# A change to a kernel

A Trainium2 kernel in raw Bass. Each change is traced through the code before it is run; then its result is given, and at the end why.

## The inputs

From the reference program:

~~~python
kernel_name = 'mk_sandwich_d1_jaxref_r4_ac2704'
_drawn_inputs = setup_inputs
def setup_inputs(seed: int=0):
    np.random.seed(seed)
    _w = jnp.asarray
    def _L0_attn_setup():
        import jax, jax.numpy as jnp
        import numpy as np
        DIM = 256
        HEADS = 16
        EPS = 1e-12
        key = jax.random.key(seed)
        ks = jax.random.split(key, 6)
        b, n, dim, h = (2, 512, DIM, HEADS)
        x = jax.random.normal(ks[0], (b, n, dim), dtype=jnp.float32)
        w_qkv = jax.random.normal(ks[1], (3 * dim, dim), dtype=jnp.float32) / np.sqrt(dim)
        w_out = jax.random.normal(ks[2], (dim, dim), dtype=jnp.float32) / np.sqrt(dim)
        b_out = jax.random.normal(ks[3], (dim,), dtype=jnp.float32) * 0.02
        norm_g = jnp.ones((1, h, 1, 1), dtype=jnp.float32)
        norm_b = jnp.zeros((1, h, 1, 1), dtype=jnp.float32)
        return {'x': x, 'w_qkv': w_qkv, 'w_out': w_out, 'b_out': b_out, 'norm_g': norm_g, 'norm_b': norm_b}
    _L0_attn_in = _L0_attn_setup()
    def _L0_ffn_setup():
        import jax, jax.numpy as jnp
        import numpy as np
        B, SEQ, DIM = (2, 1024, 256)
        E, S = (8, 128)
        HID = 4 * DIM
        SCALE = DIM ** 0.5
        def rmsnorm(x, gamma):
            n = jnp.linalg.norm(x, axis=-1, keepdims=True)
            return x / jnp.maximum(n, 1e-12) * SCALE * gamma
        key = jax.random.key(seed)
        ks = jax.random.split(key, 4)
        w_init = lambda k, shape: jax.random.normal(k, shape, dtype=jnp.float32) * 0.02
        return {'x': jax.random.normal(ks[0], (B, SEQ, DIM), dtype=jnp.float32), 'norm_gamma': jnp.ones((DIM,), jnp.float32), 'slot_norm_gamma': jnp.ones((DIM,), jnp.float32), 'slot_embeds': jax.random.normal(ks[1], (E, S, DIM), dtype=jnp.float32), 'w1': w_init(ks[2], (E, DIM, HID)), 'b1': jnp.zeros((E, HID), jnp.float32), 'w2': w_init(ks[3], (E, HID, DIM)), 'b2': jnp.zeros((E, DIM), jnp.float32)}
    _L0_ffn_in = _L0_ffn_setup()
    _d = {'L0_attn_x': _L0_attn_in['x'], 'L0_attn_w_qkv': _L0_attn_in['w_qkv'], 'L0_attn_w_out': _L0_attn_in['w_out'], 'L0_attn_b_out': _L0_attn_in['b_out'], 'L0_attn_norm_g': _L0_attn_in['norm_g'], 'L0_attn_norm_b': _L0_attn_in['norm_b'], 'L0_ffn_norm_gamma': _L0_ffn_in['norm_gamma'], 'L0_ffn_slot_norm_gamma': _L0_ffn_in['slot_norm_gamma'], 'L0_ffn_slot_embeds': _L0_ffn_in['slot_embeds'], 'L0_ffn_w1': _L0_ffn_in['w1'], 'L0_ffn_b1': _L0_ffn_in['b1'], 'L0_ffn_w2': _L0_ffn_in['w2'], 'L0_ffn_b2': _L0_ffn_in['b2']}
    _x0 = _d['L0_attn_x']
    _d['L0_attn_x'] = jax.random.normal(jax.random.fold_in(jax.random.key(seed), 1), (8, 512, 256), dtype=_x0.dtype)
    del _x0
    return _d
def setup_inputs(seed=0):
    import zlib
    import numpy as np
    out = dict(_drawn_inputs(seed))
    spreads = {'L0_attn_norm_g': (1.0, 0.2),
     'L0_attn_norm_b': (0.0, 0.1),
     'L0_ffn_norm_gamma': (1.0, 0.2),
     'L0_ffn_slot_norm_gamma': (1.0, 0.2),
     'L0_ffn_b1': (0.0, 0.1),
     'L0_ffn_b2': (0.0, 0.1)}
    factors = {'L0_attn_b_out': 4.533}
    for name, (base, spread) in spreads.items():
        noise = np.random.default_rng([zlib.crc32(name.encode()), seed]).standard_normal(out[name].shape)
        drawn = base * np.exp(spread * noise) if base else spread * noise
        out[name] = jnp.asarray(drawn.astype(out[name].dtype))
    for name, factor in factors.items():
        out[name] = (out[name] * factor).astype(out[name].dtype)
    return out
~~~

## The kernel

This version passes the check below. Parts that the changes do not touch are left out, as marked.

~~~python
from contextlib import ExitStack
import concourse.bass as bass
from concourse import mybir
from concourse.bass import ds
F32 = mybir.dt.float32
F32R = mybir.dt.float32r
ALU = mybir.AluOpType
ACT = mybir.ActivationFunctionType
AX = mybir.AxisListType
def attention_then_soft_moe(nc, x, wqkv_t, wout_t, bout, norm_g, norm_b, gamma, slot_gamma,
                            slots_in, w1, b1, w2, b2, identity, head_mask, head_pick, out):
    P = 128
    B, N, D = x.shape
    E, _, HID = w1.shape
    S = slots_in.shape[1]
    NT = N // P
    KD = D // P
    KH = HID // P
    HALVES = 2
    EH = E // HALVES
    BH = B // HALVES
    HALF = BH * S
    DZ = D + 2
    HPT = head_pick.shape[1]
# ... lines 25 to 28 left out
    GROUPS = KH // 2
# ... lines 30 to 42 left out
    with ExitStack() as ctx:
# ... lines 44 to 56 left out
        w2_mean = sb("w2_mean", [P, KH])
# ... lines 58 to 61 left out
        b1_sb = sb("b1_sb", [P, E * KH])
# ... lines 63 to 69 left out
        w2_raw = stage[:, KD * HID:].rearrange("p (k d) -> p k d", k=KH)
        both = ctx.enter_context(ExitStack())
# ... lines 72 to 84 left out
        with ExitStack() as scope:
            sb = sb_in(scope)
            at = 0
            def of_stage(*dims):
                nonlocal at
                size = dims[0] * dims[1]
                at += size
                return stage[:, at - size:at].rearrange("p (a b) -> p a b", a=dims[0])
# ... lines 93 to 147 left out
        with ExitStack() as scope:
# ... lines 149 to 152 left out
            w2_r = sb("w2_r", [P, 2, KH, D], F32R)
# ... lines 154 to 156 left out
            sl_sum = sb("sl_sum", [P, 4, HALF])
# ... lines 158 to 174 left out
        bank = [ctx.enter_context(nc.psum_tensor(f"bank{i}", [P, 512], F32)) for i in range(8)]
# ... lines 176 to 287 left out
        sl_split = sem("sl_split")
        h_in_psum = sem("h_in_psum")
        h_act = sem("h_act")
        h_hi = sem("h_hi")
        h_split = sem("h_split")
        eo_steps = sem("eo_steps")
        w1_summed = sem("w1_summed")
        sl_summed = sem("sl_summed")
# ... lines 296 to 306 left out
        w2_summed = sem("w2_summed")
        w2_centred = sem("w2_centred")
        b2_summed = sem("b2_summed")
        b2_centred = sem("b2_centred")
        mix_squared = sem("mix_squared")
        mix_rooted = sem("mix_rooted")
        mix_inverted = sem("mix_inverted")
        out_ready = sem("out_ready")
        end_mixed = sem("end_mixed")
        end_squared = sem("end_squared")
        end_rooted = sem("end_rooted")
        end_inverted = sem("end_inverted")
        end_ready = sem("end_ready")
        end_stored = sem("end_stored")
        N_CONSTS = 7
        N_BIAS = 2
        N_WARM = 11
        PAIRS = B // 2
        FIRST_SUM_AT, FIRST_MEAN_AT = (5, 6), 7
        FIRST_BIAS_AT = 8
        SECOND_SHIFT = [[], [0], [1, 2], [3], [4, 5], [6], [7], []]
        SECOND_EXP = [[], [0], [1], [2, 3], [4], [5], [6], [7]]
        BEGUN = 3
# ... lines 330 to 336 stand in the diff
            eng.wait_ge(snT_ready, KD * HALVES)
        def last_front_finished(eng):
            eng.wait_ge(heads_in_psum, B)
            eng.wait_ge(xn_split, B)
        def symmetric(b):
            return not isinstance(b, int) or b >= THIRD
        def sums_through(b, odd, it):
            if isinstance(b, int):
                return b + 1 if b < 2 else 2 + (b - 1) // 2
            return it + 3
        def is_batch(b, n):
            return isinstance(b, int) and b == n
        def xnT_bank(b, k):
            return bank[6 + k] if is_batch(b, 1) else bank[k]
        def heads_bank(b):
            return bank[4] if is_batch(b, 0) else bank[2]
        def neg_logits(b, m):
            return neg_lt0[:, m // 2, m % 2, :] if is_batch(b, 0) else neg_lt[:, m, :]
        def dispatch(b, m):
            return disp0[:, m % RING // 2, m % 2, :] if is_batch(b, 0) else disp[:, m % RING, :]
        def dispatch_cols(b, m):
            return [(neg_max0 if is_batch(b, 0) else neg_max)[:, m:m + 1],
                    (z_disp0 if is_batch(b, 0) else z_disp)[:, m:m + 1],
                    (rz_disp0 if is_batch(b, 0) else rz_disp)[:, m:m + 1]]
# ... lines 361 to 365 left out
        def experts_finished(eng):
            eng.wait_ge(eo_steps, E * HALVES * KH * BH)
            eng.wait_ge(eo_ready, E * HALVES * BH)
        def alone(eng):
            eng.nop(nofuse=True)
# ... lines 371 to 381 left out
        ALL_PRODUCTS = HALVES * KH + (E - 1) * GROUPS * PRODUCTS
        def products_through(e, g, n):
            return HALVES * KH + (e - 1) * (GROUPS * PRODUCTS) + g * PRODUCTS + n
        def tiles_through(e, g, i):
            return e * (HALVES * KH) + g * TILES + i
# ... lines 387 to 394 left out
        def right_through(e, n):
            return 2 + (e - 1) * 5 + n
# ... lines 397 to 400 left out
        def slots_raw(e, k, f):
            return slots_eo[:, ds(e * HALVES + f, 1), k * HALF:(k + 1) * HALF].rearrange("p a n -> p (a n)")
        def slot_source(e, n):
            return [None, None, sl_sum[:, 0], sl_sum[:, 3], sl_sum[:, 1], sl_sum[:, 2], slots_raw(e, 1, 1)][n]
        def w1_block(k, m, g):
            at = (m * GROUPS + g) * P
            return w1_raw[:, k, at:at + P]
# ... lines 408 to 411 left out
        def left_free(eng, e, g):
            if not is_batch(e, 1) or g:
                eng.wait_ge(h_in_psum, products_through(e, g - 1, 0))
        def right_free(eng, e, n):
            if is_batch(e, 1):
                eng.wait_ge(h_in_psum, KH if n < 2 else HALVES * KH)
            else:
                eng.wait_ge(h_in_psum, products_through(e - 1, GROUPS - 1, ORDER.index(n) + 1))
        def hidden_bank(e, i):
            if is_batch(e, 0):
# ... lines 422 to 425 left out
        def rest_of_eo(eng, b, u, h):
# ... lines 427 to 429 left out
            alone(eng)
# ... lines 431 to 437 left out
        def _(sp):
# ... lines 439 to 467 left out
            with sp.Fori(4, B) as b:
                sp.wait_ge(x_loaded, 16 * (b - 1))
                alone(sp)
# ... lines 471 to 485 left out
            def load_w2(e):
                sp.dma_start(w2_raw, w2_v[:, ds(e * KH, KH), :]).then_inc(w_loaded[1], 16)
# ... lines 488 to 549 left out
            for t in range(NT):
                sp.wait_ge(end_ready, t + 1)
                at = (B - 1) * NT + t
                sp.dma_start(out_v[:, at:at + 1, :], mix[:, 1, t:t + 1, :]).then_inc(end_stored, 16)
# ... lines 554 to 560 left out
        def _(pool):
# ... lines 562 to 573 left out
            def normalise_dispatch(b, m):
                pool.wait_ge(disp_inv, b * E + m + 1)
                alone(pool)
                nc.gpsimd.tensor_scalar(dispatch(b, m), dispatch(b, m), dispatch_cols(b, m)[2], 1.0,
                                        ALU.mult, ALU.mult).then_inc(disp_normed, 1)
            def rest_of_y(b, k):
                pool.wait_ge(y_hi, b * KD + k + 1)
                alone(pool)
                cols = slice(k * P, (k + 1) * P)
                nc.gpsimd.tensor_tensor(y_r[:, 1, :, cols], y_of(b)[:, :, cols], y_r[:, 0, :, cols].bitcast(F32),
                                        ALU.subtract).then_inc(y_split, 1)
            def centre_out_rows(j):
                pool.wait_ge(w2_summed, j + 1)
                nc.gpsimd.tensor_scalar(w2_raw[:, j, :], w2_raw[:, j, :], w2_mean[:, j:j + 1], None, ALU.subtract)\
                    .then_inc(w2_centred, 1)
            def weights_of(b, centre=False):
                for m in range(E):
                    if m in (4, 6):
                        rest_of_y(b, m // 2 - 2)
                    normalise_dispatch(b, m)
                    if centre and (b, m) in OUT_ROW_AT:
                        centre_out_rows(OUT_ROW_AT.index((b, m)))
            weights_of(0)
            with pool.Fori(1, B - 3) as b:
# ... lines 598 to 621 stand in the diff
                    pool.wait_ge(w_split[0], fills_through(e, g - 2, 2))
                s2, s3, s4 = [w1_sum[:, g % 2, n, :] for n in range(3)]
                at = (e - 1) * (4 * GROUPS) + 4 * g
                alone(pool)
                nc.gpsimd.tensor_tensor(s3, w1_block(0, 0, g), w1_block(0, 1, g), ALU.subtract).then_inc(w1_summed, 1)
                pool.wait_ge(w1_summed, at + 1)
                alone(pool)
                nc.gpsimd.tensor_tensor(w1_block(0, 1, g), w1_block(0, 1, g), w1_block(1, 1, g), ALU.add)\
                    .then_inc(w1_summed, 1)
                pool.wait_ge(w1_summed, at + 2)
                alone(pool)
                nc.gpsimd.tensor_tensor(s2, w1_block(0, 1, g), w1_block(0, 0, g), ALU.subtract).then_inc(w1_summed, 1)
                pool.wait_ge(w1_summed, at + 3)
                alone(pool)
                nc.gpsimd.tensor_tensor(s4, w1_block(1, 0, g), s2, ALU.subtract).then_inc(w1_summed, 1)
# ... lines 637 to 649 stand in the diff
                expert(e)
            expert(E - 1, last=True)
        @block.tensor
        def _(pe):
            def transpose_xn(b, first, odd=False, it=0):
                if first:
                    half_of_xn(0)
                pe.wait_ge(xn_ready, b + 1)
                if not first and not is_batch(b, 1):
                    pe.wait_ge(qT_ready, b * KD)
                    if not odd:
                        pe.wait_ge(vb_kept, sums_through(b - 1, True, it))
                for k in range(KD):
                    for t in range(NT // 2 if first or is_batch(b, 1) else 0, NT):
                        last = pe.transpose(xnT_bank(b, k)[:, t * P:(t + 1) * P], xn[:, t, k * P:(k + 1) * P], ident[:])
                    last.then_inc(xnT_in_psum, 1)
            def half_of_xn(b):
                pe.wait_ge(half_normed, b + 1)
                for k in range(KD):
                    for t in range(NT // 2):
                        pe.transpose(xnT_bank(b, k)[:, t * P:(t + 1) * P], xn[:, t, k * P:(k + 1) * P], ident[:])
            def gram_of_x(b, first):
                if first:
                    pe.wait_ge(half_split, 1)
                else:
                    pe.wait_ge(xn_split, b + 1)
                    if is_batch(b, 1):
# ... lines 677 to 699 left out
            def gram_times_k(b):
                pe.wait_ge(gram_split, b + 1)
                pe.wait_ge(wqkv_split, 2)
                if not is_batch(b, 0):
# ... lines 704 to 720 left out
            def value_sums(b):
                pair = slice(b, b + 1) if is_batch(b, 0) or is_batch(b, 1) else slice(0, 2)
# ... lines 723 to 729 left out
            def queries(b):
                pe.wait_ge(xnT_split, b + 1)
                pe.wait_ge(wqkv_split, 1)
                if is_batch(b, 1):
# ... lines 734 to 748 left out
            def outputs(b, first):
# ... lines 750 to 753 left out
                for t in range(NT):
                    for h in range(KD):
                        at = (t % 2) * D + h * P
                        last = pe.matmul(bank[6 + t // 2][:, at:at + P], qT[:, h, t * P:(t + 1) * P],
                                         heads[:, h, 1, :], start=True, stop=True)
                last.then_inc(o_in_psum, 1)
            def norms(b):
                pe.wait_ge(qGq_ready, b + 1)
                for t in range(NT):
                    for h in range(KD):
                        at = (t * KD + h) * HPT
                        last = pe.matmul(bank[3][:, at:at + HPT], qGq[:, h, t * P:(t + 1) * P], head_sel[:],
# ... lines 766 to 791 left out
            def attention(b, odd, it=0, back=True, first_back=False, second_back=False, before_y=False):
                if is_batch(b, 0) or is_batch(b, 1):
# ... lines 794 to 893 left out
            def leftover(b, m, first=False, last=False):
                at = 1 if first else 0
                if m == at:
# ... lines 897 to 902 left out
                if m == at:
# ... lines 904 to 953 left out
            def hidden(i):
                f, j = divmod(i, KH)
# ... lines 956 to 959 left out
                if j == 0:
                    pe.wait_ge(sl_split, f + 1)
                if i >= AHEAD:
                    pe.wait_ge(h_act, i - RING + (i > 2 * RING))
# ... lines 964 to 973 left out
                                         start=(first and n == 0 and c % 2 == 0), stop=(last and n == 2),
                                         skip_group_check=True)
                    done.then_inc(eo_steps, 1)
            def first_out(i):
                f, j = divmod(i, KH)
                pe.wait_ge(h_split, i + 1)
                if i == 0:
                    pe.wait_ge(w_split[1], 2)
                    pe.wait_ge(slots_ready, B * HALVES * KD)
                    pe.wait_ge(comb_shifted, B * E)
                out_rows(f, i % RING, j, j == 0, j == KH - 1)
            for i in range(HALVES * KH):
                if i % KH != 3:
                    hidden(i)
                if i % KH == 2 and i != 2:
                    hidden(i + 1)
                if i == 3:
                    hidden(i)
                for n in FIRST_OUTS.get(i, [i - 2]):
                    first_out(n)
            def product(e, g, n):
                if n in (0, 2):
# ... lines 996 to 1001 stand in the diff
                    pe.wait_ge(tile_added, added_through(e, g, 0))
                elif n in (1, 2, 4, 5):
                    pe.wait_ge(part_kept, parts_through(e, g, {1: 1, 2: 1, 4: 2, 5: 3}[n]))
                elif n == 6:
                    pe.wait_ge(tile_added, added_through(e, g, 1))
                x = chain_bank(g)
                target = [x, bank[3], x, bank[1], x, x, bank[1]][n]
                for s, (a, c) in enumerate(PASSES):
                    done = pe.matmul(target[:, :], w1_op[:, g % 2, a, LEFT_AT[n], :], slot_operand(n)[:, c, :],
                                     start=(n in (0, 3) and s == 0), stop=(s == 2), skip_group_check=True)
                done.then_inc(h_in_psum, 1)
            def expert_out(e, g, a):
                pe.wait_ge(h_split, tiles_through(e, g, OUT_NEEDS[a]))
                if a == 0:
                    pe.wait_ge(w_split[1], w2_through(e, g + 1))
                if g == 0 and a % 2 == 0:
                    pe.wait_ge(eo_ready, e * HALVES * BH - (BH if a == 0 else 0))
                j = g + GROUPS if a in (1, 2) else g
                out_rows(a // 2, a, j, g == 0 and a % 2 == 0, g == GROUPS - 1 and a % 2 == 1)
            def expert_group(e, g, before):
                product(e, g, 0)
                product(e, g, 3)
                before(0)
                product(e, g, 1)
                product(e, g, 2)
                before(1)
                product(e, g, 4)
                before(2)
                product(e, g, 5)
                product(e, g, 6)
                before(3)
# ... lines 1033 to 1044 stand in the diff
                    expert_group(e, 0, lambda a: expert_out(e - 1, GROUPS - 1, a))
                for g in range(1, GROUPS):
                    expert_group(e, g, lambda a: expert_out(e, g - 1, a))
            expert(1, first=True)
            with pe.Fori(2, E) as e:
                expert(e)
            for a in range(TILES):
                expert_out(E - 1, GROUPS - 1, a)
            def combine(b, u, last=False):
                if not (isinstance(b, int) and b < 2):
                    pe.wait_ge(out_ready, b - 1)
                tail = 2 if last else 0
                order = [(m, t) for m in range(E - tail) for t in range(NT)]
                order += [(m, t) for t in range(NT) for m in range(E - tail, E)]
                for m, t in order:
                    if t == 0 and m % EH == 0:
                        pe.wait_ge(eor_split[m // EH], b + 1)
                    if t == 0:
                        pe.wait_ge(comb_split, b * E + m + 1)
                    for n, (i, j) in enumerate(PASSES):
                        done = pe.matmul(bank[4 * u + t][:, 0:DZ], comb_r[:, m % RING, i, t * P:(t + 1) * P],
                                         eo_r[u][:, j, m, :], start=(m == 0 and n == 0),
                                         stop=(m == E - 1 and n == 2))
# ... lines 1068 to 1071 left out
            pe.wait_ge(h_act, E * HALVES * KH)
# ... lines 1073 to 1083 left out
        def _(sc):
# ... lines 1085 to 1106 left out
            def round_first():
                half = NT // 2
                sc.wait_ge(half_normed, 1)
                act_fn(xn_r[:, 0, 0:half], xn[:, 0:half], ACT.Copy).then_inc(half_hi, 1)
                sc.wait_ge(xn_ready, 1)
                act_fn(xn_r[:, 0, half:NT], xn[:, half:NT], ACT.Copy).then_inc(xn_hi, 1)
# ... lines 1113 to 1128 left out
            def round_xnT(b, odd, it=0):
                if not is_batch(b, 0):
# ... lines 1131 to 1166 left out
            def round_oT(b, first, odd, it=0):
# ... lines 1168 to 1170 left out
                for h in range(KD):
                    sc.wait_ge(oT_in_psum, b * KD + h + 1)
                    alone(sc)
# ... lines 1174 to 1190 left out
            def square_x2(b, begin, end):
                for t in range(begin, end):
# ... lines 1193 to 1198 left out
                    alone(sc)
                    at = b * NT + t
                    act_fn(squares[:], proj[:, t, :], ACT.Square, scale=-1.0,
                           bias=mv_x[:, ds(at, 1), 0:1].rearrange("p a c -> p (a c)"),
                           accum_out=x2_sq[:, ds(at, 1)]).then_inc(x2_squared, 1)
# ... lines 1204 to 1212 left out
            def attention(b, odd, it=0, front=True, following=True, back=True, end=True, first_back=False,
# ... lines 1214 to 1216 left out
                if is_batch(b, 0) or is_batch(b, 1):
# ... lines 1218 to 1260 left out
                if before_y:
                    round_yT(0, first=True, at=0)
# ... lines 1263 to 1265 left out
            def round_yT(b, first=False, at=6):
                for k in range(KD):
# ... lines 1268 to 1270 left out
                    act_fn(yT_r[:, 0, k, :], bank[at + k][:, :], ACT.Copy).then_inc(yT_hi, 1)
# ... lines 1272 to 1280 left out
            round_first()
# ... lines 1282 to 1319 left out
            def keep_slots(b, h, k):
                sc.wait_ge(slots_in_psum, (b * HALVES + h) * KD + k + 1)
                alone(sc)
                dst = slots_eo[:, h * EH * HALVES:(h + 1) * EH * HALVES, :].rearrange("p (e f) n -> p e (f n)", f=HALVES)
                at = b * S + b // BH * (KD * HALF - BH * S) + k * HALF
                act_fn(dst[:, :, ds(at, S)], bank[4 + k][:, :].rearrange("p (e s) -> p e s", e=EH), ACT.Copy,
# ... lines 1326 to 1356 left out
            def weights_of(b, second=False, last=False):
                for m in range(E):
                    if is_batch(b, 2) and m % 2:
                        square_proj(B - 1, begin=m // 2, end=m // 2 + 1)
                    if is_batch(b, 4) and m < NT:
                        square_x2(B - 1, m, m + 1)
                    if is_batch(b, b) and (b, m) in OUT_ROW_AT:
# ... lines 1364 to 1373 left out
                    if is_batch(b, 3) and m == 0:
                        root_proj(B - 1)
                    if is_batch(b, 5) and m == 0:
# ... lines 1377 to 1387 left out
            def round_weights(n, c):
                sc.wait_ge(w_loaded[n], 16)
                if n == 1:
                    sc.wait_ge(w2_centred, KH + c - 1)
# ... lines 1392 to 1394 left out
            sc.wait_ge(y_split, B * KD)
            round_dispatch(B - 1, E - 2, False)
            keep_slots(B - 1, 0, 0)
            round_dispatch(B - 1, E - 1, False)
            round_weights(0, 0)
            round_weights(0, 1)
            exp_combine(B - 1, 0)
            keep_slots(B - 1, 0, 1)
            exp_combine(B - 1, 1)
            exp_combine(B - 1, 2)
            sc.wait_ge(slots_in_psum, (B - 1) * HALVES * KD + KD)
            round_weights(1, 0)
            exp_combine(B - 1, 3)
            round_weights(1, 1)
            keep_slots(B - 1, 1, 0)
            for m in range(4, E):
                exp_combine(B - 1, m)
            def activate(i):
                sc.wait_ge(h_in_psum, i + 1)
                if i == 0:
                    sc.wait_ge(bias_loaded, 16 * N_BIAS)
                if i >= 2:
# ... lines 1417 to 1422 stand in the diff
                act_fn(act_r[:, i % RING, 0, :], act[:, i % 2, :], ACT.Copy).then_inc(h_hi, 1)
            def keep_part(e, g, i):
                sc.wait_ge(h_in_psum, products_through(e, g, [1, 4, 5][i]))
                if i == 1:
                    sc.wait_ge(h_split, tiles_through(e, g, -1))
                to = [bank[3][:, :], kept_tile(g, 3), act[:, 2, :]][i]
                act_fn(to, chain_bank(g)[:, :], ACT.Copy).then_inc(part_kept, 1)
            def gelu(e, g, i):
                tile = TILE_OF[i]
                source = [bank[3][:, :], act[:, 2, :], chain_bank(g)[:, :], kept_tile(g, 3)][i]
                if i in (0, 2):
                    sc.wait_ge(h_in_psum, products_through(e, g, 3 if i == 0 else 6))
                    sc.wait_ge(h_split, tiles_through(e, g, 0 if i else -1 if is_batch(e, 1) and g == 0 else -3))
                else:
                    sc.wait_ge(tile_added, added_through(e, g, 1 + i // 2))
                j = g + GROUPS if i in (1, 2) else g
                alone(sc)
                act_fn(kept_tile(g, tile), source, ACT.Gelu, bias=b1_sb[:, ds(e * KH + j, 1)]).then_inc(h_act, 1)
            def round_tile(e, g, i):
                tile = TILE_OF[i]
                sc.wait_ge(h_act, tiles_through(e, g, i + 1))
                sc.wait_ge(eo_steps, (tiles_through(e, g, tile + 1) - TILES) * BH)
                act_fn(act_r[:, tile, 0, :], kept_tile(g, tile), ACT.Copy).then_inc(h_hi, 1)
            def round_w1(e, g, step):
                left_free(sc, e, g)
                sc.wait_ge(w1_summed, (e - 1) * (4 * GROUPS) + 4 * g + 2 + 2 * step)
                if step == 0:
                    act_fn(w1_op[:, g % 2, 0, 0:4, :], w1_direct(g), ACT.Copy).then_inc(w_hi[0], 1)
                else:
                    act_fn(w1_op[:, g % 2, 0, 4:7, :], w1_sum[:, g % 2], ACT.Copy).then_inc(w_hi[0], 1)
            def round_w2(e, p):
                sc.wait_ge(w2_summed, 3 * e + KH)
                if p == 0:
                    sc.wait_ge(eo_steps, 56 if is_batch(e, 1) else (e - 1) * HALVES * KH * BH + 32)
                elif p == 1:
                    sc.wait_ge(eo_steps, e * HALVES * KH * BH)
# ... lines 1459 to 1461 left out
            def cast_pair(e, pair):
                right_free(sc, e, 1 if pair == 0 else 5)
                if pair:
                    sc.wait_ge(sl_summed, 4 * (e - 1) + 4)
                alone(sc)
                if pair == 0:
                    act_fn(sl_low[:, 0:2, 0], slots_eo[:, ds(e * HALVES, 1), :]
                           .rearrange("p a (k n) -> p (a k) n", k=KD), ACT.Copy).then_inc(sl_hi, 1)
                else:
                    act_fn(sl_high[:, 0:2, 0], sl_sum[:, 1:3], ACT.Copy).then_inc(sl_hi, 1)
            def cast_slots(e, n):
                right_free(sc, e, n)
                sc.wait_ge(sl_summed, 4 * (e - 1) + 4)
                act_fn(slot_operand(n)[:, 0], slot_source(e, n), ACT.Copy).then_inc(sl_hi, 1)
            def round_combine(b, u, m, first=False):
                if m == 0:
                    sc.wait_ge(comb_loaded[u], 16 * (b // 2 + 1))
                if m >= RING or not first:
                    sc.wait_ge(comb_used, b * E + m - RING + 1)
                act_fn(comb_r[:, m % RING, 0, :], comb_in[u][:, m, :], ACT.Copy).then_inc(comb_hi, 1)
            def round_eo(b, u, h):
                if not (isinstance(b, int) and b < 2):
                    sc.wait_ge(comb_used, (b - 1) * E)
# ... lines 1485 to 1492 stand in the diff
                    weights_finished(sc)
                    round_w1(1, 0, 0)
                    round_w1(1, 0, 1)
# ... lines 1496 to 1506 stand in the diff
                elif not first:
                    gelu(e - 1, GROUPS - 1, 3)
                    round_tile(e - 1, GROUPS - 1, 3)
                if 0 < g < GROUPS - 1:
                    round_w1(e, g + 1, 0)
                    round_w1(e, g + 1, 1)
                elif g and not last:
                    cast_slots(e + 1, 3)
                    cast_pair(e + 1, 0)
                keep_part(e, g, 1)
# ... lines 1517 to 1523 stand in the diff
                    round_w2(e, g)
                elif g == GROUPS - 1 and not last:
                    round_w1(e + 1, 0, 0)
                    round_w1(e + 1, 0, 1)
                gelu(e, g, 1)
                round_tile(e, g, 1)
                if g == 1:
                    round_w2(e, 2)
                gelu(e, g, 2)
                round_tile(e, g, 2)
                if g == 1:
                    round_w2(e, 3)
                if g == GROUPS - 1 and not last:
                    cast_slots(e + 1, 2)
            for g in range(GROUPS):
                expert_group(1, g, first=(g == 0))
            with sc.Fori(2, E - 1) as e:
                for g in range(GROUPS):
                    expert_group(e, g)
            for g in range(GROUPS):
                expert_group(E - 1, g, last=True)
            gelu(E - 1, GROUPS - 1, 3)
# ... lines 1546 to 1597 left out
        def _(dve):
# ... lines 1599 to 1671 left out
            def stats_of_x(b):
# ... lines 1673 to 1677 left out
                alone(dve)
# ... lines 1679 to 1733 left out
            def keep_sums(b, it=0):
                pair = slice(b, b + 1) if is_batch(b, 0) or is_batch(b, 1) else slice(0, 2)
# ... lines 1736 to 1764 left out
            def rest_of_oT(b, odd):
                for h in range(KD):
                    dve.wait_ge(oT_hi, b * KD + h + 1)
                    alone(dve)
# ... lines 1769 to 1785 left out
            def add_proj(b, begin=0, end=NT):
                if begin == 0:
# ... lines 1788 to 1790 left out
                    alone(dve)
# ... lines 1792 to 1799 left out
            def attention(b, odd, it=0, front=True, following=True, back=True, end=True, first_back=False,
# ... lines 1801 to 1803 left out
                if is_batch(b, 0) or is_batch(b, 1):
# ... lines 1805 to 1849 left out
                if before_y:
                    for k in range(KD):
                        rest_of_yT(0, k, at=0)
# ... lines 1853 to 1869 left out
            def make_y(b, free=True):
# ... lines 1871 to 1874 left out
                for t in range(NT):
                    at = b * NT + t
                    last = v.tensor_scalar(y_of(b)[:, t, :], x2[:, t, :], mv_x[:, ds(at, 1), 0:1].rearrange(
                        "p a c -> p (a c)"), sc_y[:, ds(at, 1)], ALU.subtract, ALU.mult)
                last.then_inc(y_ready, 1)
            def rest_of_yT(b, k, at=6):
                dve.wait_ge(yT_hi, b * KD + k + 1)
                v.tensor_tensor(yT_r[:, 1, k, :], bank[at + k][:, :], yT_r[:, 0, k, :].bitcast(F32),
# ... lines 1883 to 1981 left out
            def weights_of(b, second=False, last=False):
# ... lines 1983 to 1987 left out
                for m in range(E):
# ... lines 1989 to 2004 left out
                    if is_batch(b, 3) and m % 2:
                        add_proj(B - 1, m // 2, m // 2 + 1)
                    if is_batch(b, 5) and m == 4:
# ... lines 2008 to 2030 left out
                v.tensor_copy(sl_r[f][:, 0], slots_of(0, f)).then_inc(sl_hi, 1)
            def rest_of_slots(f):
                dve.wait_ge(sl_hi, f + 1)
                v.tensor_tensor(sl_r[f][:, 1], slots_of(0, f), sl_r[f][:, 0].bitcast(F32), ALU.subtract)\
                    .then_inc(sl_split, 1)
            def slots_of(e, f):
                return slots_eo[:, ds(e * HALVES + f, 1), :].rearrange("p a (k n) -> p (a k) n", k=KD)
            def rest_of_pair(e, pair):
                dve.wait_ge(sl_hi, 2 + 4 * (e - 1) + (4 if pair else 1 if is_batch(e, 1) else 2))
                alone(dve)
                hi, lo = [(sl[:, 0:2, 0], sl[:, 0:2, 1]) for sl in (sl_low, sl_high)][pair]
                v.tensor_tensor(lo, sl_sum[:, 1:3] if pair else slots_of(e, 0), hi.bitcast(F32), ALU.subtract)\
                    .then_inc(sl_split, 1)
            def rest_of_operand(e, n):
                dve.wait_ge(sl_hi, 2 + 4 * (e - 1) + (3 if n == 2 else 2 if is_batch(e, 1) else 1))
                alone(dve)
                v.tensor_tensor(slot_operand(n)[:, 1], slot_source(e, n), slot_operand(n)[:, 0].bitcast(F32),
                                ALU.subtract).then_inc(sl_split, 1)
            def split_last_operand(e):
                right_free(dve, e, 6)
                alone(dve)
                v.tensor_copy(slot_operand(6)[:, 0], slots_raw(e, 1, 1)).then_inc(sl_cast, 1)
                dve.wait_ge(sl_cast, e)
# ... lines 2054 to 2059 stand in the diff
                v.tensor_tensor(w1_op[:, g % 2, 1, cols, :], w1_sum[:, g % 2] if step else w1_direct(g),
                                w1_op[:, g % 2, 0, cols, :].bitcast(F32), ALU.subtract).then_inc(w_split[0], 1)
            def rest_of_w2(e, p):
                dve.wait_ge(w_hi[1], w2_through(e, p + 1))
                for j in (p, p + GROUPS):
                    last = v.scalar_tensor_tensor(out=w2_r[:, 1, j, :], in0=w2_raw[:, j, :],
                                                  scalar=w2_mean[:, j:j + 1], in1=w2_r[:, 0, j, :].bitcast(F32),
                                                  op0=ALU.add, op1=ALU.subtract)
                last.then_inc(w_split[1], 1)
            invert_sum(B - 1, E - 1)
            dve.wait_ge(slots_ready, BH * HALVES * KD)
            round_slots(0)
            shift_of_tokens(B - 1, False)
            rest_of_dispatch(B - 1, E - 2)
            rest_of_dispatch(B - 1, E - 1)
            shift_combine(B - 1, 0)
            shift_combine(B - 1, 1)
            rest_of_slots(0)
            shift_combine(B - 1, 2)
            rest_of_weights(0, 0)
            shift_combine(B - 1, 3)
            rest_of_weights(0, 1)
# ... lines 2082 to 2100 left out
            def keep_eo(e, f):
                dve.wait_ge(b2_centred, 2)
                if is_batch(e, 0):
                    dve.wait_ge(eo_steps, (f + 1) * KH * BH)
                else:
                    dve.wait_ge(eo_steps, (e + 1) * (HALVES * KH * BH) - (0 if f else 2 * BH))
                for c in range(BH // 2):
                    alone(dve)
# ... lines 2109 to 2120 left out
            def sum_rows(e, c):
                dve.wait_ge(w_loaded[1], 16 * (e + 1))
                cols = slice(c * KH // 2, (c + 1) * KH // 2)
                v.tensor_reduce(w2_mean[:, cols], w2_raw[:, cols, :], AX.X, ALU.add).then_inc(w2_summed, 1)
            def mean_of_rows(e):
                dve.wait_ge(w2_summed, 3 * e + KH - 1)
                v.tensor_scalar(w2_mean[:], w2_mean[:], -1.0 / D, None, ALU.mult).then_inc(w2_summed, 1)
            def centre_bias(c, step):
                es = slice(c * EH, (c + 1) * EH)
                if step == 0:
# ... lines 2131 to 2135 left out
                                    ALU.subtract).then_inc(b2_centred, 1)
            for i in range(HALVES * KH):
                if i == KH + 1:
                    keep_eo(0, 0)
                rest_of_first_act(i)
                if i == BEGUN:
                    dve.wait_ge(slots_ready, (B - 1) * HALVES * KD + KD)
                    round_slots(1)
                    rest_of_slots(1)
                for c in range(2):
                    if i == FIRST_SUM_AT[c]:
                        sum_rows(1, c)
                        centre_bias(c, 0)
                    if i == FIRST_BIAS_AT:
                        centre_bias(c, 1)
                if i == FIRST_MEAN_AT:
                    mean_of_rows(1)
                    dve.wait_ge(b2_summed, 2)
                    v.tensor_scalar(b2_mean[:], b2_mean[:], 1.0 / D, None, ALU.mult).then_inc(b2_summed, 1)
                if i == KH + 2:
                    weights_finished(dve)
                    rest_of_w1(1, 0, 0)
# ... lines 2158 to 2164 stand in the diff
                    rest_of_tile(e, g - 1, 2)
                elif not first:
                    rest_of_tile(e - 1, GROUPS - 1, 2)
                if g == 0:
                    rest_of_pair(e, 1)
                if g == 1:
                    keep_eo(e - 1, 1)
                elif g == GROUPS - 1 and not last:
                    sum_rows(e + 1, 1)
                    mean_of_rows(e + 1)
                if g:
                    rest_of_tile(e, g - 1, 3)
                elif not first:
# ... lines 2178 to 2196 stand in the diff
                    rest_of_w1(e + 1, 0, 0)
                add_tile(e, g, 1)
                if g == 0:
                    rest_of_w2(e, 0)
                rest_of_tile(e, g, 1)
                if g == 1:
                    rest_of_w2(e, 2)
                    rest_of_w2(e, 3)
                elif g == 2 and not last:
                    sum_rows(e + 1, 0)
                elif g == GROUPS - 1 and not last:
                    rest_of_w1(e + 1, 0, 1)
                    rest_of_operand(e + 1, 2)
            for g in range(GROUPS):
                expert_group(1, g, first=(g == 0))
            with dve.Fori(2, E - 1) as e:
                for g in range(GROUPS):
                    expert_group(e, g)
            for g in range(GROUPS):
                expert_group(E - 1, g, last=True)
            rest_of_tile(E - 1, GROUPS - 1, 2)
            rest_of_tile(E - 1, GROUPS - 1, 3)
# ... lines 2219 to 2229 left out
            def mix_with_x2(b, u):
# ... lines 2231 to 2236 left out
                alone(dve)
# ... lines 2238 to 2304 left out
~~~

## The check

Each version is built for the chip and then run in the instruction-level simulator with its race detector on. The run must end, and the outputs must be finite and agree with the reference within bounds. A version can fail by a data race, a semaphore race, a deadlock, NaN or inf, wrong values, a read of memory that it has not written, or a refusal by the build. The simulator fills memory that was never written with NaN and refuses most reads of bytes that still belong to an earlier tile.

## Change 1, to the kernel above

~~~diff
--- before.py
+++ after.py
@@ -330,7 +330,7 @@
         BEGUN_COMBINE = 4
         THIRD = 3
         AHEAD = 5
-        FIRST_OUTS = {0: [], 1: [], 2: [], 3: [], 4: [0], 5: [1], 6: [2, 3], 7: [4, 5]}
+        FIRST_OUTS = {0: [], 1: [], 2: [], 3: [], 4: [0], 5: [1], 6: [2, 3], 7: [4, 5], 14: [], 15: []}
         OUT_ROW_AT = [(B - 3, 3), (B - 3, 5), (B - 2, 1), (B - 2, 3), (B - 2, 5), (B - 1, 1), (B - 1, 3), (B - 1, 5)]
         def attention_finished(eng):
             eng.wait_ge(proj_ready, B)
@@ -598,24 +598,17 @@
                 weights_of(b)
             for b in range(B - 3, B):
                 weights_of(b, centre=True)
-            def combine_slots(e):
-                if not is_batch(e, 1):
-                    pool.wait_ge(sl_split, right_through(e - 1, 5))
+            def combine_first_slots():
                 t1, t2, t3, t4 = sl_sum[:, 3], sl_sum[:, 0], sl_sum[:, 1], sl_sum[:, 2]
-                at = 4 * (e - 1)
-                alone(pool)
-                nc.gpsimd.tensor_tensor(t3, slots_raw(e, 1, 1), slots_raw(e, 0, 1), ALU.subtract)\
+                nc.gpsimd.tensor_tensor(t3, slots_raw(1, 1, 1), slots_raw(1, 0, 1), ALU.subtract)\
                     .then_inc(sl_summed, 1)
-                pool.wait_ge(sl_summed, at + 1)
-                alone(pool)
-                nc.gpsimd.tensor_tensor(t1, slots_raw(e, 0, 1), slots_raw(e, 0, 0), ALU.subtract)\
+                pool.wait_ge(sl_summed, 1)
+                nc.gpsimd.tensor_tensor(t1, slots_raw(1, 0, 1), slots_raw(1, 0, 0), ALU.subtract)\
                     .then_inc(sl_summed, 1)
-                pool.wait_ge(sl_summed, at + 2)
-                alone(pool)
-                nc.gpsimd.tensor_tensor(t2, slots_raw(e, 1, 1), t1, ALU.subtract).then_inc(sl_summed, 1)
-                pool.wait_ge(sl_summed, at + 3)
-                alone(pool)
-                nc.gpsimd.tensor_tensor(t4, slots_raw(e, 1, 0), t2, ALU.subtract).then_inc(sl_summed, 1)
+                pool.wait_ge(sl_summed, 2)
+                nc.gpsimd.tensor_tensor(t2, slots_raw(1, 1, 1), t1, ALU.subtract).then_inc(sl_summed, 1)
+                pool.wait_ge(sl_summed, 3)
+                nc.gpsimd.tensor_tensor(t4, slots_raw(1, 1, 0), t2, ALU.subtract).then_inc(sl_summed, 1)
             def combine_w1(e, g):
                 pool.wait_ge(w_loaded[0], 16 * (e + 1))
                 if not is_batch(e, 1) or g >= 2:
@@ -637,13 +630,11 @@
             def expert(e, last=False):
                 combine_w1(e, 1)
                 combine_w1(e, 2)
-                if not last:
-                    combine_slots(e + 1)
                 combine_w1(e, 3)
                 if not last:
                     combine_w1(e + 1, 0)
             weights_finished(pool)
-            combine_slots(1)
+            combine_first_slots()
             combine_w1(1, 0)
             expert(1)
             with pool.Fori(2, E - 1) as e:
@@ -996,6 +987,8 @@
                     pe.wait_ge(w_split[0], fills_through(e, g, 1 + n // 2))
                 if g == 0:
                     pe.wait_ge(sl_split, right_through(e, 1 if is_batch(e, 1) and n == 0 else [2, 2, 3, 2, 4, 4, 5][n]))
+                if n == 0 and is_batch(e, 1) and g == 0:
+                    pe.wait_ge(h_act, HALVES * KH - 2)
                 if n == 3 and is_batch(e, 1) and g == 0:
                     pe.wait_ge(h_act, HALVES * KH - 1)
                 elif n == 3:
@@ -1033,12 +1026,14 @@
             def expert(e, first=False):
                 if first:
                     product(e, 0, 0)
-                    first_out(HALVES * KH - 2)
+                    first_out(HALVES * KH - 4)
                     product(e, 0, 3)
+                    first_out(HALVES * KH - 3)
                     product(e, 0, 1)
                     product(e, 0, 2)
+                    first_out(HALVES * KH - 2)
+                    product(e, 0, 4)
                     first_out(HALVES * KH - 1)
-                    product(e, 0, 4)
                     product(e, 0, 5)
                     product(e, 0, 6)
                 else:
@@ -1417,6 +1412,7 @@
                     sc.wait_ge(h_split, i - 1)
                 act_fn(act[:, i % 2, :], hidden_bank(0, i)[:, :], ACT.Gelu, bias=b1_sb[:, i % KH:i % KH + 1])\
                     .then_inc(h_act, 1)
+            def round_first(i):
                 sc.wait_ge(h_act, i + 1)
                 if i >= RING:
                     sc.wait_ge(eo_steps, (i - RING + 1) * BH)
@@ -1485,8 +1481,9 @@
                 alone(sc)
                 es = slice(h * EH, (h + 1) * EH)
                 act_fn(eo_r[u][:, 0, es, 0:D], eo_rows(b)[:, es], ACT.Copy).then_inc(eor_hi, 1)
-            for i in range(HALVES * KH):
+            for i in range(HALVES * KH - 1):
                 activate(i)
+                round_first(i)
                 if i == 0:
                     keep_slots(B - 1, 1, 1)
                 if i == KH:
@@ -1496,11 +1493,17 @@
                 if i == KH + 3:
                     cast_pair(1, 0)
             cast_slots(1, 3)
-            cast_slots(1, 2)
+            activate(HALVES * KH - 1)
             def expert_group(e, g, first=False, last=False):
                 keep_part(e, g, 0)
+                if first:
+                    round_first(HALVES * KH - 1)
+                    cast_slots(e, 2)
                 if g == 0:
                     cast_pair(e, 1)
+                if first:
+                    round_w1(e, 1, 0)
+                    round_w1(e, 1, 1)
                 if g:
                     gelu(e, g - 1, 3)
                     round_tile(e, g - 1, 3)
@@ -1517,7 +1520,7 @@
                 gelu(e, g, 0)
                 round_tile(e, g, 0)
                 keep_part(e, g, 2)
-                if g == 0:
+                if g == 0 and not first:
                     round_w1(e, 1, 0)
                     round_w1(e, 1, 1)
                 if g < 2:
@@ -2054,6 +2057,20 @@
                 alone(dve)
                 v.tensor_tensor(slot_operand(6)[:, 1], slots_raw(e, 1, 1), slot_operand(6)[:, 0].bitcast(F32),
                                 ALU.subtract).then_inc(sl_split, 1)
+            def combine_slots(e, step):
+                t1, t2, t3, t4 = sl_sum[:, 3], sl_sum[:, 0], sl_sum[:, 1], sl_sum[:, 2]
+                at = 4 * (e - 1)
+                if step:
+                    dve.wait_ge(sl_summed, at + 2)
+                    alone(dve)
+                    v.tensor_tensor(t2, slots_raw(e, 1, 1), t1, ALU.subtract).then_inc(sl_summed, 1)
+                    dve.wait_ge(sl_summed, at + 3)
+                    alone(dve)
+                    v.tensor_tensor(t4, slots_raw(e, 1, 0), t2, ALU.subtract).then_inc(sl_summed, 1)
+                else:
+                    alone(dve)
+                    v.tensor_tensor(t3, slots_raw(e, 1, 1), slots_raw(e, 0, 1), ALU.subtract).then_inc(sl_summed, 1)
+                    v.tensor_tensor(t1, slots_raw(e, 0, 1), slots_raw(e, 0, 0), ALU.subtract).then_inc(sl_summed, 1)
             def rest_of_w1(e, g, step):
                 dve.wait_ge(w_hi[0], fills_through(e, g, step + 1))
                 cols = slice(4 * step, 4 + 3 * step)
@@ -2158,7 +2175,8 @@
                     rest_of_w1(1, 0, 1)
                 if i == KH + 4:
                     rest_of_pair(1, 0)
-            rest_of_operand(1, 3)
+                if i == HALVES * KH - 2:
+                    rest_of_operand(1, 3)
             rest_of_operand(1, 2)
             def expert_group(e, g, first=False, last=False):
                 if g:
@@ -2178,19 +2196,26 @@
                     rest_of_tile(e - 1, GROUPS - 1, 3)
                 if g == 0:
                     split_last_operand(e)
+                    if first:
+                        rest_of_w1(e, 1, 0)
+                        rest_of_w1(e, 1, 1)
                 elif g < GROUPS - 1:
                     rest_of_w1(e, g + 1, 0)
                     rest_of_w1(e, g + 1, 1)
+                    if g == 2 and not last:
+                        combine_slots(e + 1, 0)
                 elif not last:
                     rest_of_operand(e + 1, 3)
                     rest_of_pair(e + 1, 0)
                 rest_of_tile(e, g, 0)
                 add_tile(e, g, 0)
+                if g == 2 and not last:
+                    combine_slots(e + 1, 1)
                 if g == 0:
                     if not first:
                         keep_eo(e - 1, 0)
-                    rest_of_w1(e, 1, 0)
-                    rest_of_w1(e, 1, 1)
+                        rest_of_w1(e, 1, 0)
+                        rest_of_w1(e, 1, 1)
                 elif g == 1:
                     rest_of_w2(e, 1)
                 elif g == GROUPS - 1 and not last:
~~~

### Trace

1. Hunks in order.
 - `FIRST_OUTS` gains `14: [], 15: []`.
 - Pool: `combine_slots(e)` becomes `combine_first_slots()` for e=1. It loses its `alone(pool)` calls, and the call inside `expert` goes. It touches `sl_sum`, `slots_eo`, `sl_summed`.
 - PE: `product(1,0,0)` gains `h_act >= 14`. The first expert now interleaves `first_out` 12, 13, 14, 15.
 - ACT: `activate` is split into `activate(i)` and `round_first(i)`. The loop stops at 14. `activate(15)` follows `cast_slots(1,3)`. `round_first(15)` and `cast_slots(1,2)` move into group 0, and `round_w1(1,1,*)` moves earlier in it.
 - DVE: new `combine_slots(e, step)` in group 2. `rest_of_operand(1,3)` moves to i=14. `rest_of_w1(1,1,*)` moves before `rest_of_tile(1,0,0)`.

 Shapes: E=8, B=8, KH=8, BH=4, GROUPS=4, so 16 first tiles. RING is not printed. Four is consistent with `i - RING + (i > 2 * RING)` and with `act_r` being indexed by four tiles.

2. Is each first output still issued exactly once? i=4..7 give 0..5. i=8..13 give the default i-2, 6..11. i=14 and 15 give none. The first expert issues 16-4=12, 13, 14, 15. All 16 appear in order, so `eo_steps` counts 4 per tile as before.

3. Does the second `round_first` break the first? `def round_first():` is defined and called as `round_first()` early in the same scalar function. The new `def round_first(i)` rebinds the name later, and the printed zero-argument call has run by then. No printed closure makes the zero-argument call afterwards.

4. Chain bank hazard. Before, `product(1,0,0)` came after `first_out(13)`, whose `h_split >= 14` implied 14 activations. Now `pe.wait_ge(h_act, HALVES * KH - 2)` gives 14 directly. The body of `hidden_bank` is left out, but the guarantee on its reads is equal. Product 3 keeps `h_act >= 15`. Product 1 accumulates into `bank[3]` after `part_kept >= 1`, and that copy is queued behind `activate(15)` on ACT. No PE write gained an earlier start over an unread tile.

5. ACT between `activate(15)` and `keep_part(1,0,0)`: before, the round's `h_act >= 16` wait stood between them. Now, if tile 15 sits in `bank[3]`, the keep overwrites a bank just read by the same engine. That is a write after a read, not a read of new data, and the Trainium skill's PSUM material calls the ScalarE queue strict FIFO. The read-after-write case, which its Vector page warns is unsafe, is `round_first(15)` reading `act[:,1]`, and `sc.wait_ge(h_act, i + 1)` = 16 guards it. Whether a detector objects to the first pair is a small remaining risk.

6. The `act` and `act_r` slots. `activate(15)` writes `act[:,1]` after `h_split >= 14`, so tile 13's remainder has been read. `round_first(15)` with RING 4 waits `eo_steps >= 12*4 = 48`. Tiles 0..11 were issued in the PE loop, so the wait can be met and slot 3 is free. The loop's last trip, i=14, waits 44, also met.

7. Deadlock walk at the join. PE `hidden(15)` needs `h_act >= 12`, which is reached. ACT `cast_slots(1,3)` needs `h_in_psum >= 16` and `sl_summed >= 4`. The second comes from Pool, behind the same `weights_finished(pool)` as before. It makes `sl_hi` 4. DVE at i=14 has finished `rest_of_first_act(14)` and waits `sl_hi >= 2+2 = 4`, which is met. `activate(15)` needs `h_split >= 14`, produced before DVE reaches that point. PE product 0 needs `sl_split >= 3` (pair 0 at i=12), fill 1 and `h_act >= 14`. That gives `h_in_psum` 17 for `keep_part(1,0,0)`.

8. Continuing the walk. `round_first(15)` lets DVE finish i=15. `cast_slots(1,2)` makes `sl_hi` 5, matching `rest_of_operand(1,2)`'s 2+3. `cast_pair(1,1)` makes 6 for `rest_of_pair(1,1)`. PE: `first_out(12)` needs `h_split` 13. Product 3 needs `sl_split` 4. `first_out(13)` needs 14. Product 1 needs `part_kept` 1. Product 2 needs `sl_split` 5. `first_out(14)` needs `h_split` 15. Product 4 needs `sl_split` 6. `first_out(15)` needs 16. Product 6 needs 7, from `split_last_operand(1)`. None of these producers waits on a later PE step.

9. Tile rounding in group 0. `round_tile` for tile 0 waits (16+1-4)*4 = 52, which `first_out(12)` supplies before product 3. Tiles 1 and 2 wait 56 and 60, and both are reached before product 4. Tile 3 waits 64. `round_w2(1,0)` waits 56, which also covers `w2_r` row 4, used by tile 12. Row 0 was used by tile 8. No premature overwrite.

10. Moved `round_w1(1,1,*)`: `left_free` with g=1 gives `h_in_psum >= products_through(1,0,0) = 16`. `w1_summed` must reach 6 and 8, from Pool's `combine_w1(1,1)`, which for e=1, g=1 has no `w_split` wait. DVE's matching `rest_of_w1` waits on `w_hi[0]`. On both engines group 1's fill follows group 0's, so the counts keep their meaning, and the later call is excluded by `not first`.

11. Does DVE's `combine_slots` overwrite sums still being read? The removed Pool wait was `sl_split` through e-1's fifth. For e=1, the ACT readers of `sl_sum` are `cast_slots` 3 and 2 and `cast_pair(1,1)`. DVE waits `sl_hi` for each in the rests. The last, `rest_of_pair(1,1)`, is in group 0. DVE's own reads are also before group 2, where the combine for e=2 starts. Between them DVE waits on later tiles, and PE produced those from the `sl_split` operands, so the reads have completed. A middle trip, e=4, has the same layout. The last trip of the Fori, e=6, combines 7. `expert_group(7, last=True)` makes no combine.

12. Counts: `combine_slots(2)` has at=4. Step 0 raises 4 to 6. Step 1 waits 6, writes t2 (7), waits 7, writes t4 (8). ACT's `cast_slots(2,3)` waits 4*1+4 = 8 in group 3, after DVE group 2. Pool's four increments come before DVE's, because ACT waited 4 before the casts that DVE waited on. t2 reads t1 behind the at+2 wait, and t4 reads t2 behind at+3. t3 and t1 write different planes, need nothing from each other, and finish in order on one engine. There is no semaphore ambiguity.

13. Does step 1 block? Between the steps DVE runs `rest_of_tile(e,2,0)` and `add_tile(e,2,0)`. ACT and PE need no new sums for those, since the first use of expert e+1's sums is in group 3. No cycle.

14. Raw data: `slots_raw(e+1,...)` reaches at most index 15 of 16. `keep_eo` in expert e writes e-1's rows only. The operands are fp32 SBUF on Vector with equal start partitions, which is legal. Pool's dropped `alone` calls leave static instructions behind plain waits, the form `centre_out_rows` already has. All Pool read-after-write waits (2 and 3) remain.

15. Weighing: no fault was found. The riskiest new access is the DVE overwrite of `sl_sum` in group 2, closed against ACT's reads by the `dve.wait_ge(sl_hi, ...)` in `rest_of_pair(e, 1)`. Next comes PE's earlier write to the chain bank, closed by `pe.wait_ge(h_act, HALVES * KH - 2)`. Residual risk is a data race around `bank[3]` on ACT or in the unprinted bank map. The forecast is a pass.

Verdict before the run: it passes the check (chance of passing: 82 in 100).

### Result

The version passed the check. It also gave the right result on a Trainium2 chip.

## Why change 1 passed

A near version failed with a data race:

~~~text
PsumBankConflict: PSUM bank conflict (core 0): PE WRITE(bank0) and the earlier Activation READ(bank0) both use PSUM bank 0, partitions 0-31, and nothing orders them: the earlier instruction is Activation instruction #497 and engine PE is only synchronized with Activation instructions through #496.
Prior Instruction I-6239 : ACT Activation wait:S[h_split]>=12 out=[dt.float32@act_set+512:[[2560, 128], [1, 512]]] in=[dt.float32@bank0_set:[[512, 128], [1, 512]], dt.float32@b1_sb_set+5:[[64, 128], [1, 1]], 1, 0] func=ActivationFunctionType.Gelu  update:S[h_act]++1
[cut]
~~~

From that version to this one:

~~~diff
--- before.py
+++ after.py
@@ -988,4 +988,6 @@
                 if g == 0:
                     pe.wait_ge(sl_split, right_through(e, 1 if is_batch(e, 1) and n == 0 else [2, 2, 3, 2, 4, 4, 5][n]))
+                if n == 0 and is_batch(e, 1) and g == 0:
+                    pe.wait_ge(h_act, HALVES * KH - 2)
                 if n == 3 and is_batch(e, 1) and g == 0:
                     pe.wait_ge(h_act, HALVES * KH - 1)
~~~

The tightest place is `product(1, 0, 0)`, whose `start=True` matmul writes `chain_bank(0)`. The near version's message names bank 0 as the bank written. Its ACT read waits `S[h_split]>=12`, which is `i - 1` for i = 13, so the unordered read is `activate(13)`.

Before the change, the PE loop issued `first_out(13)` at i = 15. That call waits `h_split >= 14`, so the Gelu of tile 13 had read its bank first. The entries `14: [], 15: []` in `FIRST_OUTS` move tiles 12 and 13 past product 0. The last output ahead of it is then `first_out(11)`, which waits only `h_split >= 12`. The wait inside `hidden(15)` is `h_act >= 12` if RING is 4, and RING is not printed. Product 0's own wait `sl_split >= 3` reaches one tile further: DVE makes that increment in `rest_of_pair(1, 0)` at i = 12, after `rest_of_first_act(12)`. That covers ACT through tile 12's rounding, the instruction just before `activate(13)`, which fits the message's #496 and #497.

The added `pe.wait_ge(h_act, HALVES * KH - 2)` demands 14, and `activate(13)` makes the 14th increment. That wait and its `if` are the only lines by which the near version differs.

The PSUM page gives the rule: two engines must not be in one bank and quadrant at once, and TensorE against ScalarE raises `PSUM_COLLISION`. The near version on a chip: not run.

The other moves hold by count. `round_first(15)` needs `eo_steps >= 48`, supplied by tiles 0 to 11. DVE rewrites `sl_sum` only after `rest_of_pair(1, 1)` has waited `sl_hi >= 6`.

The trace in hindsight. The forecast was right. Step 4 decided it: it tied product 0 to the old `h_split >= 14` and found the same 14 in the new `h_act` wait. It did not work out what would remain without that line; the answer is `first_out(11)` with 12 and `sl_split >= 3`, which reaches tile 12 and stops one short of `activate(13)`. Step 15 ranked this bank second, behind the `sl_sum` overwrite.



ACT's `keep_part(1, 0, 0)` after `activate(15)` draws no objection, but that does not settle step 5's doubt: `hidden_bank(0, 15)` is `bank[2]`, not the `bank[3]` that the keep writes. Steps 6 and 7 rest on RING = 4, an inference declared in step 1. Step 4 rests on the unprinted `hidden_bank`, step 9 on the unprinted `TILE_OF`, and step 14 on the unprinted body of `keep_eo`.

To carry over. When a change delays matmuls past another PE write, list the waits that went with them and find which one had shown that the written PSUM bank was already read. Then check that a remaining or added wait reaches that reader's count.
